# A change to a kernel

A Trainium2 kernel in raw Bass. Each change is traced through the code before it is run; then its result is given, and at the end why.

## The inputs

The reference program's inputs, by name, type and shape:

~~~text
L0_attn_normalized_resid_pre: float32 [16, 512, 128]
L0_attn_Qs: float32 [16, 128, 64]
L0_attn_Qbs: float32 [16, 64]
L0_attn_Ks: float32 [16, 128, 64]
L0_attn_Kbs: float32 [16, 64]
L0_attn_Vs: float32 [16, 128, 64]
L0_attn_Vbs: float32 [16, 64]
L0_attn_O: float32 [16, 64, 128]
L0_attn_Ob: float32 [128]
L0_ffn_w_gate: float32 [352, 128]
L0_ffn_w_up: float32 [352, 128]
L0_ffn_w_down: float32 [128, 352]
~~~

## The kernel

This version passes the check below. Parts that the changes do not touch are left out, as marked.

~~~python
import concourse.bass as bass
from concourse import mybir
from contextlib import ExitStack
def preln_block_kernel(nc, x, wq, bq, wk, bk, wv, bv, wo, bo, w_gate, w_up, w_down, out):
    f32, f32r, i32 = mybir.dt.float32, mybir.dt.float32r, mybir.dt.int32
    bf16 = mybir.dt.bfloat16
    ALU, ACT, AX = mybir.AluOpType, mybir.ActivationFunctionType, mybir.AxisListType
    NB, SEQ, D = x.shape
    NH, _, DH = wq.shape
    NI = w_gate.shape[0]
    P = 128
    NT = SEQ // P
    NPAIR = NH // 2
    HEADS, PAIRS, GROUPS, TILES = NB * NH, NB * NPAIR, NB * NH // 4, NB * NT
    ICH = [(a, min(P, NI - a)) for a in range(0, NI, P)]
    BLK = 16
    XBLK, HBLK = D // BLK, NI // BLK
    EPS, MASKED = 1e-5, -1e30
    ROUND = 1.5 * 2 ** 22
    SHRINK = 1 - 2.0 ** -22
    EXPONENT = 0x7F800000
    S_CHUNKS = [[(3, 0, 512)], [(2, 0, 384), (0, 384, 128)], [(1, 0, 256)]]
    T_CHUNKS = [[(0, 0, 512)], [(1, 0, 384), (3, 384, 128)], [(2, 0, 256)]]
    CHUNK_AT, CHUNK_LEN = [0, 512, 1024], [512, 512, 256]
    P_AT = {j: CHUNK_AT[c] + o for c, ch in enumerate(T_CHUNKS) for j, o, _ in ch}
    PLEN = sum(CHUNK_LEN)
    FIN, OPROJ, ZT, PV, SCORE, MAXT, MAXS, PROJ = 22, 23, 24, 25, 26, 30, 31, 33
    VPROJ, XT, XNORM, XSTAT, LOAD = 34, 35, 36, 37, 39
    FSTAT, FSCALE, FQUANT, FUP, FH1, FH2, FTR, FDOWN = 7, 6, 5, 4, 3, 2, 1, 0
    PERIOD = 2 * NH
    TURNS = NB // 2 - 1
    xv = x.rearrange("b (j p) d -> b p j d", p=P)
    ov = out.rearrange("b (j p) d -> (b j) p d", p=P)
    ctx = ExitStack()
    with ctx:
        def sb(name, shape, dt=f32):
            return ctx.enter_context(nc.sbuf_tensor(name, shape, dt))
        def sem(name):
            return ctx.enter_context(nc.semaphore(name))
        wq_in = sb("wq_in", [P, NH, DH])
        wk_in = sb("wk_in", [P, NH, DH])
        wv_in = sb("wv_in", [P, NH, DH])
        bq_row = sb("bq_row", [1, NH * DH])
        bk_row = sb("bk_row", [1, NH * DH])
        bv_row = sb("bv_row", [1, NH * DH])
        wo_sb = sb("wo_sb", [P, NPAIR, D])
        bo_col = sb("bo_col", [P, 1])
        wg_in = sb("wg_in", [P, len(ICH), D])
        wu_in = sb("wu_in", [P, len(ICH), D])
        wd_in = sb("wd_in", [P, NI])
        ident = sb("ident", [P, P])
        diff = sb("diff", [P, P])
        unit0 = sb("unit0", [1, P])
        mask = sb("mask", [P, SEQ], bf16)
        half_pow = sb("half_pow", [P, NT])
        qa = sb("qa", [P, P])
        ka = sb("ka", [P, P])
        a_hi = sb("a_hi", [P, NH, P], f32r)
        a_lo = sb("a_lo", [P, NH, P], f32r)
        va_hi = sb("va_hi", [P, NH * DH], f32r)
        va_lo = sb("va_lo", [P, NH * DH], f32r)
        wgT = sb("wgT", [P, NI])
        wuT = sb("wuT", [P, NI])
        wdT = sb("wdT", [P, len(ICH), D])
        x_in = sb("x_in", [P, 2, NT, D])
        xstat = sb("xstat", [P, NT, 6])
        xmv = sb("xmv", [P, NT, 2])
        xvar = sb("xvar", [P, NT])
        xrstd = sb("xrstd", [P, NT])
# ... lines 70 to 73 left out
        q_lo = sb("q_lo", [P, 8, SEQ], f32r)
        v1 = sb("v1", [P, 2, NT, NH, DH + 1])
        rowmax = sb("rowmax", [P, 2, 4 * NT])
        negmax = sb("negmax", [4 * NT, 2, P], f32r)
# ... lines 78 to 90 left out
        xqT = sb("xqT", [P, P])
        th = sb("th", [P, NI])
        ha = sb("ha", [P, NI])
        hh = sb("hh", [P, NI])
        hq = sb("hq", [P, NI])
        hqT = sb("hqT", [P, len(ICH), P])
        y_out = sb("y_out", [P, 2, D])
        q_max = sb("q_max", [P, HBLK])
        q_scale = sb("q_scale", [P, HBLK])
        q_rec = sb("q_rec", [P, HBLK])
        q_y = sb("q_y", [P, NI])
        q_e = sb("q_e", [P, NI])
        bank = [ctx.enter_context(nc.psum_tensor(f"bank{i}", [P, 512], f32)) for i in range(8)]
        s_bank, t_bank = bank[0:2], bank[2:4]
        aux, zb, acc = bank[4:6], bank[6], bank[7]
        passed = sem("passed")
        ld_w, ld_f = sem("ld_w"), sem("ld_f")
        consts_set, diff_set = sem("consts_set"), sem("diff_set")
        dve_set = sem("dve_set")
        prep_pe, prep_act, prep_dve = sem("prep_pe"), sem("prep_act"), sem("prep_dve")
        wquant = sem("wquant")
        x_loaded, x_stats, x_rstd, x_normed = sem("x_loaded"), sem("x_stats"), sem("x_rstd"), sem("x_normed")
        xt_done, xhi_done, xlo_done = sem("xt_done"), sem("xhi_done"), sem("xlo_done")
        v_done, v_taken = sem("v_done"), sem("v_taken")
        proj_done, qhi_done, qlo_done = sem("proj_done"), sem("qhi_done"), sem("qlo_done")
        s_done = [sem(f"s_done{c}") for c in range(3)]
        s_maxed = [sem(f"s_maxed{c}") for c in range(3)]
        maxt_done, neg_done, neg_placed = sem("maxt_done"), sem("neg_done"), sem("neg_placed")
        t_done = [sem(f"t_done{c}") for c in range(3)]
        exp_done = [sem(f"exp_done{c}") for c in range(3)]
        masked, pv_done, z_normed = sem("masked"), sem("pv_done"), sem("z_normed")
        zt_done, zt_taken, o_done, attn_taken = sem("zt_done"), sem("zt_taken"), sem("o_done"), sem("attn_taken")
        fin_done, x1_done = sem("fin_done"), sem("x1_done")
        f_stats, f_rstd, f_quant = sem("f_stats"), sem("f_rstd"), sem("f_quant")
        xqt_done, xqt_taken = sem("xqt_done"), sem("xqt_taken")
        gate_done, tanh_done, gate_taken = sem("gate_done"), sem("tanh_done"), sem("gate_taken")
        up_done, h_done, hquant = sem("up_done"), sem("h_done"), sem("hquant")
        ht_done, ht_taken, down_done, y_done = sem("ht_done"), sem("ht_taken"), sem("down_done"), sem("y_done")
        stored = [sem("stored0"), sem("stored1")]
        class Slot:
            def __init__(self, t, turn=None):
                self.t, self.turn = t, turn
            def due(self, lead, limit, every=1, phase=0):
                n = self.t + lead - phase
                if n % every:
                    return None
                k = n // every
                if self.turn is None and not 0 <= k < limit:
                    return None
                return k
            def n(self, k, every=1, each=1):
                if self.turn is None:
                    return each * k
                return self.turn * (each * PERIOD // every) + each * k
        def wait(eng, s, sm, k, every=1, each=1):
            if s.turn is None:
                if k > 0:
                    eng.wait_ge(sm, each * k)
            else:
                assert k > 0
                eng.wait_ge(sm, s.n(k, every, each))
        def wait_alone(eng, s, sm, k, every=1, each=1):
            wait(eng, s, sm, k, every, each)
            eng.sem_inc(passed, 1)
        def walk(eng, do):
            for t in range(-LOAD, 0):
                do(Slot(t))
            with eng.Fori(0, TURNS) as turn:
                for t in range(PERIOD):
                    do(Slot(t, turn))
            for t in range(TURNS * PERIOD, HEADS):
                do(Slot(t))
        def aux_users(s):
            users = []
            def add(kind, k, sm, every=1):
                if k is not None:
                    users.append((kind, k, sm, every))
            add("fin", s.due(FIN, NB, NH, NH - 1), x1_done, NH)
            add("xqT", s.due(FUP, TILES, 4), xqt_taken, 4)
            add("hqT", s.due(FTR, TILES, 4), ht_taken, 4)
            add("down", s.due(FDOWN, TILES, 4), y_done, 4)
            add("maxT", s.due(MAXT, GROUPS, 4, 3), neg_done, 4)
            add("xT", s.due(XT, NB, NH), xlo_done, NH)
            vc = s.due(VPROJ, NB * NH)
            if vc is not None and vc % NH < 2 * NT:
                add("v", vc // NH * 2 * NT + vc % NH, v_taken, 2)
            add("proj", s.due(PROJ, HEADS), qlo_done, 1)
            add("gate", s.due(FUP, TILES, 4), gate_taken, 4)
            add("up", s.due(FUP, TILES, 4), h_done, 4)
            add("zT", s.due(ZT, PAIRS, 2, 1), zt_taken, 2)
            return users
        aux_at, in_turn = {}, 0
# ... lines 183 to 189 left out
        assert in_turn % 2 == 0
        def aux_of(s, kind):
            return aux[aux_at[s.t, kind] % 2]
        def wait_aux_free(s, kind):
            at = aux_at[s.t, kind]
            if at < 2:
                return
            t, (_, k, sm, every) = users_seen[at - 2]
            if s.turn is None and 0 <= t < PERIOD:
                k += (TURNS - 1) * PERIOD // every
            wait(nc.tensor, s, sm, k + 1, every)
        block = ctx.enter_context(nc.Block())
        @block.sync
        def _(sp):
            sp.sem_inc(stored[0], 16)
            sp.sem_inc(stored[1], 16)
            for dst, src in ((wq_in, wq), (wk_in, wk), (wv_in, wv)):
                sp.dma_start(dst[:, :, :], src.rearrange("h d k -> d h k")).then_inc(ld_w, 16)
            for dst, src in ((bq_row, bq), (bk_row, bk), (bv_row, bv)):
                sp.dma_start(dst[:, :], src.rearrange("(o h) k -> o (h k)", o=1)).then_inc(ld_w, 16)
            sp.dma_start(wo_sb[:, :, :], wo.rearrange("(p a) k d -> (a k) p d", a=2)).then_inc(ld_w, 16)
            sp.dma_start(bo_col[:, :], bo.rearrange("(d o) -> d o", o=1)).then_inc(ld_w, 16)
            for dst, src in ((wg_in, w_gate), (wu_in, w_up)):
                for c, (a, m) in enumerate(ICH):
                    sp.dma_start(dst[0:m, c, :], src[a:a + m, :]).then_inc(ld_f, 16)
            sp.dma_start(wd_in[:, :], w_down).then_inc(ld_f, 16)
            def do(s):
                b = s.due(LOAD, NB, NH)
                if b is not None:
                    src = xv[b] if s.turn is None else xv[s.n(b, NH) & (NB - 1)]
                    wait_alone(sp, s, x1_done, b - 1, NH)
                    sp.dma_start(x_in[:, b % 2, :, :], src).then_inc(x_loaded, 16)
                g = s.due(MAXT, GROUPS, 4, 3)
                if g is not None:
                    wait_alone(sp, s, neg_done, g + 1, 4)
                    wait(sp, s, qlo_done, 4 * g + 4, 1)
                    at = 4 * (g % 2)
                    sp.dma_start(q_lo[0:1, at:at + 4, :].bitcast(f32),
                                 negmax[:, g % 2, :].bitcast(f32)).then_inc(neg_placed, 16)
                f = s.due(FDOWN, TILES, 4)
                if f is not None:
                    dst = ov[f] if s.turn is None else ov[s.n(f, 4)]
                    wait_alone(sp, s, y_done, f + 1, 4)
                    sp.dma_start(dst, y_out[:, f % 2, :]).then_inc(stored[f % 2], 16)
            walk(sp, do)
            sp.wait_ge(stored[0], 16 * (TILES // 2 + 1))
            sp.wait_ge(stored[1], 16 * (TILES // 2 + 1))
        @block.gpsimd
        def _(pool):
            nc.gpsimd.memset(ident[:, :], 1.0)
            nc.gpsimd.memset(half_pow[:, :], -0.5)
            nc.gpsimd.memset(unit0[:, :], 0.0)
            nc.gpsimd.memset(mask[:, :], 0.0)
            pool.drain()
            nc.gpsimd.memset(unit0[0:1, 0:1], 1.0)
            nc.gpsimd.affine_select(ident[:, :], ident[:, :], pattern=[[-1, P]], compare_op=ALU.is_equal,
                                    fill=0.0, base=0, channel_multiplier=1)
            nc.gpsimd.affine_select(mask[:, SEQ - P:SEQ], mask[:, SEQ - P:SEQ], pattern=[[-1, P]],
                                    compare_op=ALU.is_ge, fill=MASKED, base=0, channel_multiplier=1)
            pool.drain()
            nc.gpsimd.tensor_copy(diff[:, :], ident[:, :])
            pool.drain()
            nc.gpsimd.memset(diff[0:1, :], -1.0)
            pool.drain()
            nc.gpsimd.memset(diff[:, 0:1], 0.0)
            pool.drain()
            pool.sem_inc(consts_set, 1)
            def do(s):
                h = s.due(SCORE, HEADS)
                b = s.due(XSTAT, NB, NH)
                f = s.due(FSTAT, TILES, 4)
                if b is not None:
                    wait_alone(pool, s, x_stats, b + 1, NH)
                    nc.gpsimd.tensor_scalar(xvar[:, :], xmv[:, :, 1], EPS, None, ALU.add)
                    pool.drain()
                    nc.gpsimd.tensor_tensor(xrstd[:, :], xvar[:, :], half_pow[:, :], ALU.pow).then_inc(x_rstd, 1)
                if f is not None:
                    wait_alone(pool, s, f_stats, f + 1, 4)
                    nc.gpsimd.tensor_scalar(fvar[:, :], fmv[:, 1:2], EPS, None, ALU.add)
                    pool.drain()
                    nc.gpsimd.tensor_tensor(frstd[:, :], fvar[:, :], half_pow[:, 0:1], ALU.pow).then_inc(f_rstd, 1)
                if h is not None:
                    for c, chunk in enumerate(T_CHUNKS):
                        wait_alone(pool, s, exp_done[c], h + 1)
                        for j, _, _ in chunk:
                            blk = probs[:, h % 2, P_AT[j]:P_AT[j] + P]
                            last = nc.gpsimd.affine_select(blk, blk, pattern=[[1, P]], compare_op=ALU.is_ge,
                                                           fill=0.0, base=0, channel_multiplier=-1)
                    last.then_inc(masked, 1)
            walk(pool, do)
        @block.scalar
        def _(act):
            for p in range(NPAIR):
                act.wait_ge(prep_pe, 2 * p + 1)
                nc.scalar.activation(qa[:, :], s_bank[0][:, 0:P], ACT.Copy, scale=DH ** -0.5).then_inc(prep_act, 1)
                act.wait_ge(prep_pe, 2 * p + 2)
                nc.scalar.activation(a_hi[:, 2 * p, :], t_bank[0][:, 0:P], ACT.Copy)
                nc.scalar.activation(a_hi[:, 2 * p + 1, :], t_bank[1][:, 0:P], ACT.Copy).then_inc(prep_act, 1)
            for n in range(2):
                act.wait_ge(prep_pe, 2 * NPAIR + n + 1)
                nc.scalar.activation(va_hi[:, 512 * n:512 * n + 512], s_bank[n][:, :],
                                     ACT.Copy).then_inc(prep_act, 1)
            act.wait_ge(prep_pe, 2 * NPAIR + 3)
            nc.scalar.activation(wgT[:, :], t_bank[0][:, 0:NI], ACT.Copy)
            nc.scalar.activation(wuT[:, :], t_bank[1][:, 0:NI], ACT.Copy)
            for c, (a, m) in enumerate(ICH):
                last = nc.scalar.activation(wdT[0:m, c, :], acc[0:m, P * c:P * c + P], ACT.Copy)
            last.then_inc(prep_act, 1)
            def do(s):
                fd, ft = s.due(FUP, TILES, 4), s.due(FTR, TILES, 4)
                h = s.due(SCORE, HEADS)
                def exp(c):
                    if h is None:
                        return
                    wait(act, s, t_done[c], h + 1)
                    if c == 0:
                        wait(act, s, pv_done, h - 1)
                    at, m = CHUNK_AT[c], CHUNK_LEN[c]
                    nc.scalar.activation(probs[:, h % 2, at:at + m], t_bank[(3 * h + c) % 2][:, 0:m],
                                         ACT.Exp).then_inc(exp_done[c], 1)
                b = s.due(OPROJ, NB, NH, NH - 1)
                if fd is not None:
                    wait(act, s, xqt_done, fd + 1, 4)
                    wait(act, s, up_done, fd, 4)
                    nc.scalar.activation(xqT[:, :], aux_of(s, "xqT")[:, 0:P], ACT.Copy).then_inc(xqt_taken, 1)
                if ft is not None:
                    wait(act, s, ht_done, ft + 1, 4)
                    wait(act, s, down_done, ft, 4)
                    nc.scalar.activation(hqT[:, 0:2, :], aux_of(s, "hqT")[:, 0:2 * P], ACT.Copy)
                    m = ICH[2][1]
                    nc.scalar.activation(hqT[0:m, 2, :], aux_of(s, "hqT")[0:m, 2 * P:3 * P], ACT.Copy).then_inc(ht_taken, 1)
                exp(0)
                g = s.due(MAXT, GROUPS, 4, 3)
                if g is not None:
                    wait(act, s, maxt_done, g + 1, 4)
                    wait(act, s, neg_placed, g - 1, 4, 16)
                    nc.scalar.activation(negmax[:, g % 2, :], aux_of(s, "maxT")[0:4 * NT, 0:P], ACT.Copy,
                                         scale=-1.0).then_inc(neg_done, 1)
                xb = s.due(XT, NB, NH)
                if xb is not None:
                    wait(act, s, xt_done, xb + 1, NH)
                    wait(act, s, t_done[2], NH * (xb - 1))
                    nc.scalar.activation(x_hi[:, xb % 2, :], aux_of(s, "xT")[:, :], ACT.Copy).then_inc(xhi_done, 1)
                vc = s.due(VPROJ, NB * NH)
                if vc is not None and vc % NH < 2 * NT:
                    vb, c = vc // NH, vc % NH
                    wait(act, s, v_done, 2 * NT * vb + c + 1, 2)
                    if c == 0:
                        wait(act, s, pv_done, NH * (vb - 1))
                    j, n = c // 2, c % 2
                    nc.scalar.activation(v1[:, vb % 2, j, NH // 2 * n:NH // 2 * (n + 1), 0:DH],
                                         aux_of(s, "v")[:, :].rearrange("p (h k) -> p h k", k=DH),
                                         ACT.Copy).then_inc(v_taken, 1)
                hp = s.due(PROJ, HEADS)
                if hp is not None:
                    wait(act, s, proj_done, hp + 1)
                    wait(act, s, t_done[2], hp - 7)
                    nc.scalar.activation(q_hi[:, hp % 8, :], aux_of(s, "proj")[:, :], ACT.Copy).then_inc(qhi_done, 1)
                exp(1)
                if fd is not None:
                    wait(act, s, gate_done, fd + 1, 4)
                    wait(act, s, gate_taken, fd, 4)
                    nc.scalar.activation(th[:, :], aux_of(s, "gate")[:, 0:NI], ACT.Tanh, scale=0.5).then_inc(tanh_done, 1)
                exp(2)
                p = s.due(ZT, PAIRS, 2, 1)
                if p is not None:
                    wait(act, s, zt_done, p + 1, 2)
                    wait(act, s, o_done, p - 1, 2)
                    nc.scalar.activation(zT[:, p % 2, :], aux_of(s, "zT")[:, :], ACT.Copy).then_inc(zt_taken, 1)
                if b is not None:
                    wait(act, s, o_done, NPAIR * (b + 1), 2)
                    wait(act, s, fin_done, b, NH)
                    nc.scalar.activation(attnT[:, :], acc[:, :], ACT.Identity,
                                         bias=bo_col[:, 0:1]).then_inc(attn_taken, 1)
            walk(act, do)
        @block.vector
        def _(dve):
            def blocks(ap):
                return ap.rearrange("p (n k) -> p n k", k=BLK)
            def over_block(ap, m, nb):
                return ap.rearrange("p (n o) -> p n o", o=1).to_broadcast([m, nb, BLK])
            def fp4_scale(src, m, nb):
                nc.vector.tensor_reduce(q_max[0:m, 0:nb], blocks(src), AX.X, ALU.max, apply_absolute_value=True)
                dve.drain()
                nc.vector.tensor_scalar(q_scale[0:m, 0:nb], q_max[0:m, 0:nb], 1.0 / 6.0, 1e-12, ALU.mult, ALU.max)
                dve.drain()
                nc.vector.reciprocal(q_rec[0:m, 0:nb], q_scale[0:m, 0:nb])
                dve.drain()
            def fp4_units(src, m, nb):
                n = nb * BLK
                y, e = q_y[0:m, 0:n], q_e[0:m, 0:n]
                nc.vector.scalar_tensor_tensor(blocks(y), blocks(src), SHRINK,
                                               over_block(q_rec[0:m, 0:nb], m, nb), ALU.mult, ALU.mult)
                dve.drain()
                nc.vector.tensor_scalar(e.bitcast(i32), y.bitcast(i32), EXPONENT, None, ALU.bitwise_and)
                dve.drain()
                nc.vector.tensor_scalar(e, e, 1.0, None, ALU.max)
                dve.drain()
            def fp4_round(dst, m, nb):
                n = nb * BLK
                y, e = q_y[0:m, 0:n], q_e[0:m, 0:n]
                nc.vector.scalar_tensor_tensor(y, e, ROUND, y, ALU.mult, ALU.add)
                dve.drain()
                nc.vector.scalar_tensor_tensor(y, e, -ROUND, y, ALU.mult, ALU.add)
                dve.drain()
                return nc.vector.tensor_tensor(blocks(dst), blocks(y), over_block(q_scale[0:m, 0:nb], m, nb),
                                               ALU.mult)
            nc.vector.memset(xn[:, :, 0:1], 1.0)
            nc.vector.memset(v1[:, 0, :, :, DH:DH + 1], 1.0)
            nc.vector.memset(v1[:, 1, :, :, DH:DH + 1], 1.0).then_inc(dve_set, 1)
            dve.wait_ge(ld_f, 16 * (2 * len(ICH) + 1))
            for w in (wg_in, wu_in):
                for c, (a, m) in enumerate(ICH):
                    fp4_scale(w[0:m, c, :], m, XBLK)
                    fp4_units(w[0:m, c, :], m, XBLK)
                    fp4_round(w[0:m, c, :], m, XBLK)
                    dve.drain()
            fp4_scale(wd_in[:, :], P, HBLK)
            fp4_units(wd_in[:, :], P, HBLK)
            fp4_round(wd_in[:, :], P, HBLK).then_inc(wquant, 1)
            for p in range(NPAIR):
                dve.wait_ge(prep_pe, 2 * p + 1)
                dve.wait_ge(prep_act, 2 * p + 1)
                nc.vector.tensor_copy(ka[:, :], s_bank[0][:, P:2 * P]).then_inc(prep_dve, 1)
                dve.wait_ge(prep_act, 2 * p + 2)
                for a in range(2):
                    last = nc.vector.tensor_tensor(a_lo[:, 2 * p + a, :], t_bank[a][:, 0:P],
                                                   a_hi[:, 2 * p + a, :].bitcast(f32), ALU.subtract)
                last.then_inc(prep_dve, 1)
            for n in range(2):
                dve.wait_ge(prep_act, 2 * NPAIR + n + 1)
                nc.vector.tensor_tensor(va_lo[:, 512 * n:512 * n + 512], s_bank[n][:, :],
                                        va_hi[:, 512 * n:512 * n + 512].bitcast(f32),
                                        ALU.subtract).then_inc(prep_dve, 1)
            def do(s):
                h = s.due(MAXS, HEADS)
                def row_max(c):
                    if h is None:
                        return
                    g = h // 4
                    if c == 0 and h % 4 == 0:
                        wait(dve, s, maxt_done, g - 1, 4)
                    wait_alone(dve, s, s_done[c], h + 1)
                    for i, at, m in S_CHUNKS[c]:
                        col = NT * (h % 4) + i
                        last = nc.vector.tensor_tensor_reduce(
                            out=junk[:, h % 2, i, 0:m], in0=s_bank[(3 * h + c) % 2][:, at:at + m],
                            in1=mask[:, SEQ - m:SEQ], scale=1.0, scalar=-3e38, op0=ALU.add, op1=ALU.max,
                            accum_out=rowmax[:, g % 2, col:col + 1])
                    last.then_inc(s_maxed[c], 1)
# ... lines 440 to 453 left out
                if b is not None:
                    wait(dve, s, fin_done, b + 1, NH)
                    nc.vector.tensor_tensor(x1[:, b % 2, :, :], aux_of(s, "fin")[:, :].rearrange("p (j d) -> p j d", d=D),
                                            x_in[:, b % 2, :, :], ALU.add).then_inc(x1_done, 1)
                f = s.due(FDOWN, TILES, 4)
                if f is not None:
                    wait(dve, s, down_done, f + 1, 4)
                    wait(dve, s, stored[f % 2], f // 2 + 1, 8, 16)
                    nc.vector.tensor_tensor(y_out[:, f % 2, :], aux_of(s, "down")[:, 0:D], x1[:, f // NT % 2, f % NT, :],
                                            ALU.add).then_inc(y_done, 1)
                row_max(1)
                fq, f1, f2 = s.due(FQUANT, TILES, 4), s.due(FH1, TILES, 4), s.due(FH2, TILES, 4)
# ... lines 466 to 470 left out
                if f2 is not None:
                    wait(dve, s, ht_done, f2, 4)
                    fp4_round(hq[:, :], P, HBLK).then_inc(hquant, 1)
                hp = s.due(PROJ, HEADS)
                if hp is not None:
                    wait(dve, s, qhi_done, hp + 1)
                    nc.vector.tensor_tensor(q_lo[:, hp % 8, :], aux_of(s, "proj")[:, :], q_hi[:, hp % 8, :].bitcast(f32),
                                            ALU.subtract).then_inc(qlo_done, 1)
                b = s.due(XT, NB, NH)
                if b is not None:
                    wait(dve, s, xhi_done, b + 1, NH)
                    nc.vector.tensor_tensor(x_lo[:, b % 2, :], aux_of(s, "xT")[:, :], x_hi[:, b % 2, :].bitcast(f32),
                                            ALU.subtract).then_inc(xlo_done, 1)
                row_max(2)
                f = s.due(FUP, TILES, 4)
# ... lines 486 to 511 left out
                if fs is not None:
                    wait(dve, s, f_rstd, fs + 1, 4)
                    nc.vector.tensor_scalar(fn[:, :], x1[:, fs // NT % 2, fs % NT, :], fmv[:, 0:1], frstd[:, 0:1],
                                            ALU.subtract, ALU.mult)
                    dve.drain()
                    fp4_scale(fn[:, :], P, XBLK)
                if fq is not None:
                    wait(dve, s, xqt_done, fq, 4)
                    fp4_round(xq[:, :], P, XBLK).then_inc(f_quant, 1)
                if f1 is not None:
                    fp4_units(hh[:, :], P, HBLK)
                f = s.due(FSTAT, TILES, 4)
                if f is not None:
                    if f % NT == 0:
                        wait(dve, s, x1_done, f // NT + 1, NH)
                    nc.vector.bn_stats(fstat[:, :], x1[:, f // NT % 2, f % NT, :])
                    dve.drain()
                    nc.vector.bn_aggr(fmv[:, :], fstat[:, :]).then_inc(f_stats, 1)
            walk(dve, do)
        @block.tensor
        def _(pe):
            def split3(dst, st, mv, first=True):
                nc.tensor.matmul(dst, st[0], mv[0], start=True, stop=False)
                nc.tensor.matmul(dst, st[0], mv[1], start=False, stop=False)
                return nc.tensor.matmul(dst, st[1], mv[0], start=False, stop=True)
            pe.wait_ge(ld_w, 16 * 8)
            pe.wait_ge(consts_set, 1)
            for p in range(NPAIR):
                if p:
                    pe.wait_ge(prep_dve, 2 * p - 1)
                for w, row, at in ((wq_in, bq_row, 0), (wk_in, bk_row, P)):
                    nc.tensor.matmul(s_bank[0][:, at:at + P], w[:, 2 * p:2 * p + 2, :], diff[:, :],
                                     start=True, stop=False)
                    last = nc.tensor.matmul(s_bank[0][:, at:at + P], row[0:1, P * p:P * p + P], unit0[0:1, :],
                                            start=False, stop=True)
                last.then_inc(prep_pe, 1)
                pe.wait_ge(prep_dve, 2 * p + 1)
                for a in range(2):
                    last = nc.tensor.matmul(t_bank[a][:, 0:P], qa[DH * a:DH * a + DH, :],
                                            ka[DH * a:DH * a + DH, :], start=True, stop=True)
                last.then_inc(prep_pe, 1)
            for n in range(2):
                nc.tensor.matmul(s_bank[n][:, :], diff[:, :], wv_in[:, NH // 2 * n:NH // 2 * (n + 1), :],
                                 start=True, stop=False)
                nc.tensor.matmul(s_bank[n][:, :], unit0[0:1, :], bv_row[0:1, 512 * n:512 * n + 512],
                                 start=False, stop=True).then_inc(prep_pe, 1)
            pe.wait_ge(prep_dve, 2 * NPAIR)
            pe.wait_ge(wquant, 1)
            for w, dst in ((wg_in, t_bank[0]), (wu_in, t_bank[1])):
                for c, (a, m) in enumerate(ICH):
                    nc.tensor.transpose(dst[:, a:a + m], w[0:m, c, :], ident[0:m, 0:m])
            for c, (a, m) in enumerate(ICH):
                last = nc.tensor.transpose(acc[0:m, P * c:P * c + P], wd_in[:, a:a + m], ident[:, :])
            last.then_inc(prep_pe, 1)
            pe.wait_ge(prep_act, 2 * NPAIR + 3)
            pe.wait_ge(prep_dve, 2 * NPAIR + 2)
            pe.wait_ge(dve_set, 1)
            def do(s):
                hs, ht, hp, hv = (s.due(n, HEADS) for n in (MAXS, SCORE, PROJ, PV))
                def max_scores(c):
                    if hs is None:
                        return
                    b = hs // NH % 2
                    if c == 0:
                        wait(pe, s, qhi_done, hs + 1)
                        wait(pe, s, s_maxed[1], hs)
                    if c == 1:
                        wait(pe, s, s_maxed[2], hs)
                    if c == 2:
                        wait(pe, s, s_maxed[0], hs + 1)
                    for i, at, m in S_CHUNKS[c]:
                        last = nc.tensor.matmul(s_bank[(3 * hs + c) % 2][:, at:at + m],
                                                q_hi[:, hs % 8, P * i:P * i + P], x_hi[:, b, 0:m],
                                                start=True, stop=True)
                    last.then_inc(s_done[c], 1)
# ... lines 587 to 604 left out
                def values(tiles):
# ... lines 606 to 610 left out
                        wait(pe, s, z_normed, hv)
                        if hv % NH == 0:
                            wait(pe, s, v_taken, 2 * NT * (hv // NH + 1), 2)
                    for i in tiles:
                        for j in range(i + 1):
                            at = P_AT[j] + P * (i - j)
                            last = nc.tensor.matmul(zb[:, (DH + 1) * i:(DH + 1) * (i + 1)],
                                                    probs[:, hv % 2, at:at + P], v1[:, b, j, hv % NH, :],
                                                    start=(j == 0), stop=(j == i))
                    if tiles[-1] == NT - 1:
                        last.then_inc(pv_done, 1)
                fd, ft, fy = s.due(FUP, TILES, 4), s.due(FTR, TILES, 4), s.due(FDOWN, TILES, 4)
                max_scores(0)
                b = s.due(FIN, NB, NH, NH - 1)
                if b is not None:
                    wait(pe, s, attn_taken, b + 1, NH)
                    wait_aux_free(s, "fin")
                    for j in range(NT):
                        last = nc.tensor.transpose(aux_of(s, "fin")[:, P * j:P * j + P], attnT[:, P * j:P * j + P], ident[:, :])
                    last.then_inc(fin_done, 1)
                scores(0)
                if fd is not None:
                    wait(pe, s, f_quant, fd + 1, 4)
                    wait_aux_free(s, "xqT")
                    nc.tensor.transpose(aux_of(s, "xqT")[:, 0:P], xq[:, :], ident[:, :]).then_inc(xqt_done, 1)
                if ft is not None:
                    wait(pe, s, hquant, ft + 1, 4)
                    wait_aux_free(s, "hqT")
                    for c, (a, m) in enumerate(ICH):
                        last = nc.tensor.transpose(aux_of(s, "hqT")[0:m, P * c:P * c + P], hq[:, a:a + m], ident[:, :])
                    last.then_inc(ht_done, 1)
                if fy is not None:
# ... lines 643 to 650 left out
                if g is not None:
                    wait(pe, s, s_maxed[1], 4 * g + 4)
                    wait(pe, s, s_maxed[2], 4 * g + 4)
                    wait_aux_free(s, "maxT")
                    nc.tensor.transpose(aux_of(s, "maxT")[0:4 * NT, 0:P], rowmax[:, g % 2, :], ident[:, :]).then_inc(maxt_done, 1)
                b = s.due(XT, NB, NH)
                if b is not None:
# ... lines 658 to 680 left out
                if fd is not None:
                    wait(pe, s, xqt_taken, fd + 1, 4)
                    wait_aux_free(s, "gate")
                    nc.tensor.matmul(aux_of(s, "gate")[:, 0:NI], xqT[:, :], wgT[:, :], start=True, stop=True).then_inc(gate_done, 1)
                values([0, 1, 2])
                if fd is not None:
                    wait_aux_free(s, "up")
                    nc.tensor.matmul(aux_of(s, "up")[:, 0:NI], xqT[:, :], wuT[:, :], start=True, stop=True).then_inc(up_done, 1)
                scores(2)
                values([3])
# ... lines 691 to 698 left out
                if p is not None:
                    wait(pe, s, zt_taken, p + 1, 2)
                    if p % NPAIR == 0:
                        wait(pe, s, attn_taken, p // NPAIR, NH)
                    nc.tensor.matmul(acc[:, :], wo_sb[:, p % NPAIR, :], zT[:, p % 2, :], start=(p % NPAIR == 0),
                                     stop=(p % NPAIR == NPAIR - 1)).then_inc(o_done, 1)
            walk(pe, do)
_INS = ['L0_attn_normalized_resid_pre', 'L0_attn_Qs', 'L0_attn_Qbs', 'L0_attn_Ks', 'L0_attn_Kbs', 'L0_attn_Vs',
        'L0_attn_Vbs', 'L0_attn_O', 'L0_attn_Ob', 'L0_ffn_w_gate', 'L0_ffn_w_up', 'L0_ffn_w_down']
def kernel(**inputs):
# ... lines 709 to 714 left out
    for name in _INS:
        a = _np.ascontiguousarray(inputs[name])
        arrays[f"in_{name}"] = a
        args.append(nc.dram_tensor(f"in_{name}", a.shape, _mybir.dt.from_np(a.dtype), kind="ExternalInput").ap())
    shape = inputs[_INS[0]].shape
    args.append(nc.dram_tensor("out_x", shape, _mybir.dt.float32, kind="ExternalOutput").ap())
# ... lines 721 to 723 left out
~~~

## The check

Each version is built for the chip and then run in the instruction-level simulator with its race detector on. The run must end, and the outputs must be finite and agree with the reference within bounds. A version can fail by a data race, a semaphore race, a deadlock, NaN or inf, wrong values, a read of memory that it has not written, or a refusal by the build. The simulator fills memory that was never written with NaN and refuses most reads of bytes that still belong to an earlier tile. The race detector takes semaphore waits and drains, with what follows from them, as order. Queue order serves between TensorE's matmuls and transposes, except in the row-tile case below; on another engine it does not order a compute instruction's write after an earlier compute instruction's read, whatever the distance. It also counts as data races, when nothing orders them, two engines on one PSUM bank and 32-partition quadrant, reads included; two matmuls from different row tiles of one tiling mode into one bank and quadrant; and two Pool instructions in which different Q7 cores both read or both write the same 16 partitions, the cores being counted from each operand's start partition. A wait on an engine's compute instruction covers its earlier compute instructions. Most reads of SBUF or PSUM bytes last written under another tensor's name are refused, padding included.

## Change 1, to the kernel above

~~~diff
--- before.py
+++ after.py
@@ -27,6 +27,7 @@
     FIN, OPROJ, ZT, PV, SCORE, MAXT, MAXS, PROJ = 22, 23, 24, 25, 26, 30, 31, 33
     VPROJ, XT, XNORM, XSTAT, LOAD = 34, 35, 36, 37, 39
     FSTAT, FSCALE, FQUANT, FUP, FH1, FH2, FTR, FDOWN = 7, 6, 5, 4, 3, 2, 1, 0
+    WQUANT, WT = -16, -8
     PERIOD = 2 * NH
     TURNS = NB // 2 - 1
     xv = x.rearrange("b (j p) d -> b p j d", p=P)
@@ -53,8 +54,8 @@
         unit0 = sb("unit0", [1, P])
         mask = sb("mask", [P, SEQ], bf16)
         half_pow = sb("half_pow", [P, NT])
-        qa = sb("qa", [P, P])
-        ka = sb("ka", [P, P])
+        qa = sb("qa", [P, 2, P])
+        ka = sb("ka", [P, 2, P])
         a_hi = sb("a_hi", [P, NH, P], f32r)
         a_lo = sb("a_lo", [P, NH, P], f32r)
         va_hi = sb("va_hi", [P, NH * DH], f32r)
@@ -107,8 +108,10 @@
         ld_w, ld_f = sem("ld_w"), sem("ld_f")
         consts_set, diff_set = sem("consts_set"), sem("diff_set")
         dve_set = sem("dve_set")
-        prep_pe, prep_act, prep_dve = sem("prep_pe"), sem("prep_act"), sem("prep_dve")
-        wquant = sem("wquant")
+        qk_done, qa_set, ka_set = sem("qk_done"), sem("qa_set"), sem("ka_set")
+        am_done, ahi_set, alo_set = sem("am_done"), sem("ahi_set"), sem("alo_set")
+        vw_done, vahi_set, valo_set = sem("vw_done"), sem("vahi_set"), sem("valo_set")
+        wquant, wt_done, wt_taken = sem("wquant"), sem("wt_done"), sem("wt_taken")
         x_loaded, x_stats, x_rstd, x_normed = sem("x_loaded"), sem("x_stats"), sem("x_rstd"), sem("x_normed")
         xt_done, xhi_done, xlo_done = sem("xt_done"), sem("xhi_done"), sem("xlo_done")
         v_done, v_taken = sem("v_done"), sem("v_taken")
@@ -165,6 +168,9 @@
             def add(kind, k, sm, every=1):
                 if k is not None:
                     users.append((kind, k, sm, every))
+            if s.t == WT:
+                for n, kind in enumerate(("wg", "wu", "wd")):
+                    add(kind, n, wt_taken)
             add("fin", s.due(FIN, NB, NH, NH - 1), x1_done, NH)
             add("xqT", s.due(FUP, TILES, 4), xqt_taken, 4)
             add("hqT", s.due(FTR, TILES, 4), ht_taken, 4)
@@ -279,22 +285,22 @@
             walk(pool, do)
         @block.scalar
         def _(act):
-            for p in range(NPAIR):
-                act.wait_ge(prep_pe, 2 * p + 1)
-                nc.scalar.activation(qa[:, :], s_bank[0][:, 0:P], ACT.Copy, scale=DH ** -0.5).then_inc(prep_act, 1)
-                act.wait_ge(prep_pe, 2 * p + 2)
-                nc.scalar.activation(a_hi[:, 2 * p, :], t_bank[0][:, 0:P], ACT.Copy)
-                nc.scalar.activation(a_hi[:, 2 * p + 1, :], t_bank[1][:, 0:P], ACT.Copy).then_inc(prep_act, 1)
+            for p in range(NPAIR + 1):
+                if p < NPAIR:
+                    act.wait_ge(qk_done, p + 1)
+                    if p >= 2:
+                        act.wait_ge(am_done, p - 1)
+                    nc.scalar.activation(qa[:, p % 2, :], s_bank[p % 2][:, 0:P], ACT.Copy,
+                                         scale=DH ** -0.5).then_inc(qa_set, 1)
+                if p >= 1:
+                    act.wait_ge(am_done, p)
+                    nc.scalar.activation(a_hi[:, 2 * p - 2:2 * p, :],
+                                         t_bank[(p - 1) % 2][:, 0:2 * P].rearrange("p (h f) -> p h f", f=P),
+                                         ACT.Copy).then_inc(ahi_set, 1)
             for n in range(2):
-                act.wait_ge(prep_pe, 2 * NPAIR + n + 1)
+                act.wait_ge(vw_done, n + 1)
                 nc.scalar.activation(va_hi[:, 512 * n:512 * n + 512], s_bank[n][:, :],
-                                     ACT.Copy).then_inc(prep_act, 1)
-            act.wait_ge(prep_pe, 2 * NPAIR + 3)
-            nc.scalar.activation(wgT[:, :], t_bank[0][:, 0:NI], ACT.Copy)
-            nc.scalar.activation(wuT[:, :], t_bank[1][:, 0:NI], ACT.Copy)
-            for c, (a, m) in enumerate(ICH):
-                last = nc.scalar.activation(wdT[0:m, c, :], acc[0:m, P * c:P * c + P], ACT.Copy)
-            last.then_inc(prep_act, 1)
+                                     ACT.Copy).then_inc(vahi_set, 1)
             def do(s):
                 fd, ft = s.due(FUP, TILES, 4), s.due(FTR, TILES, 4)
                 h = s.due(SCORE, HEADS)
@@ -307,6 +313,14 @@
                     at, m = CHUNK_AT[c], CHUNK_LEN[c]
                     nc.scalar.activation(probs[:, h % 2, at:at + m], t_bank[(3 * h + c) % 2][:, 0:m],
                                          ACT.Exp).then_inc(exp_done[c], 1)
+                if s.t == WT:
+                    for n, (kind, dst) in enumerate((("wg", wgT), ("wu", wuT))):
+                        act.wait_ge(wt_done, n + 1)
+                        nc.scalar.activation(dst[:, :], aux_of(s, kind)[:, 0:NI], ACT.Copy).then_inc(wt_taken, 1)
+                    act.wait_ge(wt_done, 3)
+                    for c, (a, m) in enumerate(ICH):
+                        last = nc.scalar.activation(wdT[0:m, c, :], aux_of(s, "wd")[0:m, P * c:P * c + P], ACT.Copy)
+                    last.then_inc(wt_taken, 1)
                 b = s.due(OPROJ, NB, NH, NH - 1)
                 if fd is not None:
                     wait(act, s, xqt_done, fd + 1, 4)
@@ -397,31 +411,33 @@
             nc.vector.memset(xn[:, :, 0:1], 1.0)
             nc.vector.memset(v1[:, 0, :, :, DH:DH + 1], 1.0)
             nc.vector.memset(v1[:, 1, :, :, DH:DH + 1], 1.0).then_inc(dve_set, 1)
-            dve.wait_ge(ld_f, 16 * (2 * len(ICH) + 1))
-            for w in (wg_in, wu_in):
-                for c, (a, m) in enumerate(ICH):
-                    fp4_scale(w[0:m, c, :], m, XBLK)
-                    fp4_units(w[0:m, c, :], m, XBLK)
-                    fp4_round(w[0:m, c, :], m, XBLK)
-                    dve.drain()
-            fp4_scale(wd_in[:, :], P, HBLK)
-            fp4_units(wd_in[:, :], P, HBLK)
-            fp4_round(wd_in[:, :], P, HBLK).then_inc(wquant, 1)
-            for p in range(NPAIR):
-                dve.wait_ge(prep_pe, 2 * p + 1)
-                dve.wait_ge(prep_act, 2 * p + 1)
-                nc.vector.tensor_copy(ka[:, :], s_bank[0][:, P:2 * P]).then_inc(prep_dve, 1)
-                dve.wait_ge(prep_act, 2 * p + 2)
-                for a in range(2):
-                    last = nc.vector.tensor_tensor(a_lo[:, 2 * p + a, :], t_bank[a][:, 0:P],
-                                                   a_hi[:, 2 * p + a, :].bitcast(f32), ALU.subtract)
-                last.then_inc(prep_dve, 1)
+            for p in range(NPAIR + 1):
+                if p < NPAIR:
+                    dve.wait_ge(qa_set, p + 1)
+                    if p >= 2:
+                        dve.wait_ge(am_done, p - 1)
+                    nc.vector.tensor_copy(ka[:, p % 2, :], s_bank[p % 2][:, P:2 * P]).then_inc(ka_set, 1)
+                if p >= 1:
+                    dve.wait_ge(ahi_set, p)
+                    nc.vector.tensor_tensor(a_lo[:, 2 * p - 2:2 * p, :],
+                                            t_bank[(p - 1) % 2][:, 0:2 * P].rearrange("p (h f) -> p h f", f=P),
+                                            a_hi[:, 2 * p - 2:2 * p, :].bitcast(f32),
+                                            ALU.subtract).then_inc(alo_set, 1)
             for n in range(2):
-                dve.wait_ge(prep_act, 2 * NPAIR + n + 1)
+                dve.wait_ge(vahi_set, n + 1)
                 nc.vector.tensor_tensor(va_lo[:, 512 * n:512 * n + 512], s_bank[n][:, :],
                                         va_hi[:, 512 * n:512 * n + 512].bitcast(f32),
-                                        ALU.subtract).then_inc(prep_dve, 1)
+                                        ALU.subtract).then_inc(valo_set, 1)
+            pieces = [(m, w[0:m, c, :], XBLK) for w in (wg_in, wu_in) for c, (a, m) in enumerate(ICH)]
+            pieces.append((P, wd_in[:, :], HBLK))
             def do(s):
+                if s.turn is None and 0 <= s.t - WQUANT < len(pieces):
+                    m, w, nb = pieces[s.t - WQUANT]
+                    dve.wait_ge(ld_f, 16 * len(pieces))
+                    dve.drain()
+                    fp4_scale(w, m, nb)
+                    fp4_units(w, m, nb)
+                    fp4_round(w, m, nb).then_inc(wquant, 1)
                 h = s.due(MAXS, HEADS)
                 def row_max(c):
                     if h is None:
@@ -530,41 +546,40 @@
             walk(dve, do)
         @block.tensor
         def _(pe):
-            def split3(dst, st, mv, first=True):
+            def split3(dst, st, mv):
                 nc.tensor.matmul(dst, st[0], mv[0], start=True, stop=False)
                 nc.tensor.matmul(dst, st[0], mv[1], start=False, stop=False)
                 return nc.tensor.matmul(dst, st[1], mv[0], start=False, stop=True)
             pe.wait_ge(ld_w, 16 * 8)
             pe.wait_ge(consts_set, 1)
-            for p in range(NPAIR):
-                if p:
-                    pe.wait_ge(prep_dve, 2 * p - 1)
-                for w, row, at in ((wq_in, bq_row, 0), (wk_in, bk_row, P)):
-                    nc.tensor.matmul(s_bank[0][:, at:at + P], w[:, 2 * p:2 * p + 2, :], diff[:, :],
-                                     start=True, stop=False)
-                    last = nc.tensor.matmul(s_bank[0][:, at:at + P], row[0:1, P * p:P * p + P], unit0[0:1, :],
-                                            start=False, stop=True)
-                last.then_inc(prep_pe, 1)
-                pe.wait_ge(prep_dve, 2 * p + 1)
-                for a in range(2):
-                    last = nc.tensor.matmul(t_bank[a][:, 0:P], qa[DH * a:DH * a + DH, :],
-                                            ka[DH * a:DH * a + DH, :], start=True, stop=True)
-                last.then_inc(prep_pe, 1)
+            for p in range(NPAIR + 1):
+                if p < NPAIR:
+                    if p >= 2:
+                        pe.wait_ge(qa_set, p - 1)
+                        pe.wait_ge(ka_set, p - 1)
+                    for w, row, at in ((wq_in, bq_row, 0), (wk_in, bk_row, P)):
+                        nc.tensor.matmul(s_bank[p % 2][:, at:at + P], w[:, 2 * p:2 * p + 2, :], diff[:, :],
+                                         start=True, stop=False)
+                        last = nc.tensor.matmul(s_bank[p % 2][:, at:at + P], row[0:1, P * p:P * p + P],
+                                                unit0[0:1, :], start=False, stop=True)
+                    last.then_inc(qk_done, 1)
+                if p >= 1:
+                    pe.wait_ge(qa_set, p)
+                    pe.wait_ge(ka_set, p)
+                    if p >= 3:
+                        pe.wait_ge(alo_set, p - 2)
+                    for a in range(2):
+                        last = nc.tensor.matmul(t_bank[(p - 1) % 2][:, P * a:P * a + P],
+                                                qa[DH * a:DH * a + DH, (p - 1) % 2, :],
+                                                ka[DH * a:DH * a + DH, (p - 1) % 2, :], start=True, stop=True)
+                    last.then_inc(am_done, 1)
             for n in range(2):
                 nc.tensor.matmul(s_bank[n][:, :], diff[:, :], wv_in[:, NH // 2 * n:NH // 2 * (n + 1), :],
                                  start=True, stop=False)
                 nc.tensor.matmul(s_bank[n][:, :], unit0[0:1, :], bv_row[0:1, 512 * n:512 * n + 512],
-                                 start=False, stop=True).then_inc(prep_pe, 1)
-            pe.wait_ge(prep_dve, 2 * NPAIR)
-            pe.wait_ge(wquant, 1)
-            for w, dst in ((wg_in, t_bank[0]), (wu_in, t_bank[1])):
-                for c, (a, m) in enumerate(ICH):
-                    nc.tensor.transpose(dst[:, a:a + m], w[0:m, c, :], ident[0:m, 0:m])
-            for c, (a, m) in enumerate(ICH):
-                last = nc.tensor.transpose(acc[0:m, P * c:P * c + P], wd_in[:, a:a + m], ident[:, :])
-            last.then_inc(prep_pe, 1)
-            pe.wait_ge(prep_act, 2 * NPAIR + 3)
-            pe.wait_ge(prep_dve, 2 * NPAIR + 2)
+                                 start=False, stop=True).then_inc(vw_done, 1)
+            pe.wait_ge(alo_set, NPAIR)
+            pe.wait_ge(valo_set, 2)
             pe.wait_ge(dve_set, 1)
             def do(s):
                 hs, ht, hp, hv = (s.due(n, HEADS) for n in (MAXS, SCORE, PROJ, PV))
@@ -620,6 +635,18 @@
                     if tiles[-1] == NT - 1:
                         last.then_inc(pv_done, 1)
                 fd, ft, fy = s.due(FUP, TILES, 4), s.due(FTR, TILES, 4), s.due(FDOWN, TILES, 4)
+                if s.t == WT:
+                    pe.wait_ge(wquant, 2 * len(ICH) + 1)
+                    for kind, w in (("wg", wg_in), ("wu", wu_in)):
+                        wait_aux_free(s, kind)
+                        for c, (a, m) in enumerate(ICH):
+                            last = nc.tensor.transpose(aux_of(s, kind)[:, a:a + m], w[0:m, c, :], ident[0:m, 0:m])
+                        last.then_inc(wt_done, 1)
+                    wait_aux_free(s, "wd")
+                    for c, (a, m) in enumerate(ICH):
+                        last = nc.tensor.transpose(aux_of(s, "wd")[0:m, P * c:P * c + P], wd_in[:, a:a + m],
+                                                   ident[:, :])
+                    last.then_inc(wt_done, 1)
                 max_scores(0)
                 b = s.due(FIN, NB, NH, NH - 1)
                 if b is not None:
~~~

### Trace

1. The diff, hunk by hunk.
- Constants `WQUANT, WT = -16, -8`, both prologue slots.
- `qa`, `ka` grow to `[P, 2, P]`, indexed by `p % 2`.
- `prep_pe/act/dve` give way to `qk_done`, `qa_set`, `ka_set`, `am_done`, `ahi_set`, `alo_set`, `vw_done`, `vahi_set`, `valo_set`, `wt_done`, `wt_taken`.
- `aux_users` gains "wg", "wu", "wd" at slot `WT`, released by `wt_taken`.
- ScalarE prep is skewed by one pair; it reads `s_bank[p % 2]` and both heads from one `t_bank`.
- ScalarE copies of `wgT`, `wuT`, `wdT` move to slot -8 and read aux banks.
- VectorE prep is skewed likewise; weight quantisation moves into slots -16 onward, one piece per slot.
- TensorE: `split3` loses an unused argument; prep is skewed; the two `qa`·`ka` matmuls write one bank at columns `P * a`.
- TensorE weight transposes move to slot -8, into aux banks.

2. Shapes. `va_hi` is filled in two pieces of 512, so NH·DH = 1024. The pair slice `w[:, 2 * p:2 * p + 2, :]` gives P output partitions, so DH = 64, NH = 16, NPAIR = 8. The code uses `ICH[2]` and `hqT[:, 0:2, :]`, so `len(ICH)` = 3 and `len(pieces)` = 7, which equals the old `2 * len(ICH) + 1`. SBUF grows by 2 × 512 B per partition, too little to sum.

3. `s_bank` in prep. Can TensorE overwrite a bank still being read, or both readers meet on it? Trip p=0 writes bank 0, p=1 writes bank 1, with no earlier reader. Trip p=2 rewrites bank 0 after `qa_set >= 1` and `ka_set >= 1`; p=7 rewrites bank 1 after both reach 6, covering pair 5. ScalarE reads columns 0:128 after `qk_done >= p + 1`; VectorE reads 128:256 after `dve.wait_ge(qa_set, p + 1)`, so it follows ScalarE and, through it, the matmuls. The V matmuls come after trip p=8, which waits `qa_set >= 8`, `ka_set >= 8`; both banks are free by then. The second group's `start=True` clears bits only after the first group has finished, as matmuls complete in program order. Closed.

4. `qa`/`ka` slots. The write for pair p lands in slot `p % 2`, last read by the matmuls of pair p−2, whose increment brings `am_done` to p−1. Both engines have `wait_ge(am_done, p - 1)` for p ≥ 2: p=2 waits 1, p=7 waits 6. The reads at trip p use slot `(p - 1) % 2` after `qa_set >= p` and `ka_set >= p`. Both directions are ordered.

5. `t_bank` against its readers. Trip p=1 writes `t_bank[0]`, p=2 `t_bank[1]`, p=3 `t_bank[0]` again after `alo_set >= 1`, p=8 `t_bank[1]` after `alo_set >= 6`, the read of trip p=6. VectorE's read waits `ahi_set >= p`, so ScalarE's read precedes it and `alo_set` covers both. No cycle arises: TensorE at p=1 needs `qa_set`, `ka_set` = 1, which need only `qk_done` = 1; ScalarE at p=2 needs `qk_done` = 3 and `am_done` = 1, both issued without `ahi_set`.

6. The two matmuls inside one trip. The lines are
`nc.tensor.matmul(t_bank[(p - 1) % 2][:, P * a:P * a + P], qa[DH * a:DH * a + DH, (p - 1) % 2, :], ka[DH * a:DH * a + DH, (p - 1) % 2, :], ...)`.
At p=1, a=0: operands on partitions 0–63, output `t_bank[0]` columns 0:128, partitions 0–127. At a=1: operands on partitions 64–127, output `t_bank[0]` columns 128:256, partitions 0–127. Are these different row tiles in one bank and quadrant? The Trainium skill, "TensorE: Matmul & The Clock Gate", states that the row of the tile position follows the partition at which the operands start, and that matmuls in distinct row groups run concurrently. So a=0 sits at row 0 and a=1 at row 64, both with 64 rows, one tiling mode. Both outputs span all four quadrants of one 2 KiB bank. The loop holds no wait or drain between them; the increment `last.then_inc(am_done, 1)` comes only after the second. The Trainium skill, "PSUM — Partial Sum Buffer", states that different row tiles cannot access one bank at the same time, that software must synchronise them, and that a different address in the same bank and quadrant still collides. The old code wrote `t_bank[a]`, one bank per row tile, and that separation is gone. The check excludes exactly this case from TensorE queue order. The pair is a data race on every trip from p=1 to p=8.

7. Removed waits. The old `prep_act >= 2 * NPAIR + 3` before the walk covered `a_hi`, `va_hi` and the transposed weights. Now `alo_set >= 8` and `valo_set >= 2` imply `ahi_set` = 8 and `vahi_set` = 2. TensorE has no explicit wait on `wt_taken` at the gate matmul that reads `wgT`. Its first gate matmul is at slot −FUP = −4 and waits `xqt_taken >= 1`, a ScalarE instruction of slot −4, later than the copies of slot −8; a wait on an engine's compute instruction covers its earlier compute instructions. `wdT` is first read at slot 0, later still.

8. Quantisation at slots −16 to −10. `ld_f` receives 3 + 3 + 1 = 7 DMAs, and the wait is 16 · 7 = 112, the full count. The scratch `q_max`, `q_scale`, `q_y`, `q_e` is shared: `dve.drain()` opens each piece, ordering it after the previous `fp4_round`. The first FFN use of the scratch is at slot −FSCALE = −6, where `dve.drain()` precedes `fp4_scale`. `wquant` reaches 7 at slot −10, and TensorE waits `2 * len(ICH) + 1` = 7 at slot −8.

9. Aux banks at slot −8. `s.t == WT` holds once, since loop and tail slots have t ≥ 0. The users are ordered wg, wu, wd on TensorE and ScalarE alike, ahead of the slot's other users. "wd" reuses the bank of "wg" and waits `wt_taken >= 0 + 1`; the next two users wait 2 and 3. ScalarE increments `wt_taken` three times, after `wt_done` 1, 2, 3. "wg" waits on a user of slot −9, which does not depend on slot −8. Three more users shift the parity of all later banks; lines 183 to 189, which build `aux_at`, are left out, and so are parts of `scores` and `values`, so nothing is concluded from them. Output widths are NI ≤ 384 and 3 · 128 = 384 columns, inside a bank.

10. Weighing. Steps 3, 4, 5, 7 and 8 close on printed waits, and step 9 closes as far as the printed lines go. Step 6 does not close: the row-0 and row-64 matmuls write `t_bank[0]` back to back at prep trip p=1, before the walk begins, on every schedule. No printed operand breaks a build rule: the `rearrange` views of PSUM keep dim 0 as the partition. The forecast is that the race detector stops on this pair first, as a PSUM bank conflict between row tiles.

Verdict before the run: it fails with a data race (chance of passing: 4 in 100).

### Result

The version failed with a data race.

~~~text
PsumBankConflict: PSUM bank conflict (core 0): PE WRITE(bank2) and the earlier PE WRITE(bank2) both use PSUM bank 2, partitions 0-31, and nothing orders them: the earlier instruction is PE instruction #9 and engine PE is only synchronized with PE instructions through #4. PSUM collision: two Tensor Engine matmuls from different row tiles (stationary operands at SBUF partitions 0 and 64, tiling mode 64x128) write the same PSUM bank quadrant (partitions 0-127 and 0-127) without ordering. The PE array runs different row tiles of one tiling mode concurrently; on trn2 this is NRT error 1004 (PSUM_COLLISION) at 4 or more fp32 columns per matmul and silently wrong sums at 1-2 columns.
Prior Instruction I-4801 :  PE Matmult wait:S[ka_set]>=1 out=[dt.float32@bank2_set:[[512, 128], [1, 128]]] in=[dt.float32@ka_set:[[256, 64], [1, 128]], dt.float32@qa_set:[[256, 64], [1, 128]]] start_tensor_calc=True stop_tensor_calc=True tile_size=(64, 128) tile_position=(0, 0) 
Current Instruction I-4802 :  PE Matmult out=[dt.float32@bank2_set+128:[[512, 128], [1, 128]]] in=[dt.float32@ka_set+16384:[[256, 64], [1, 128]], dt.float32@qa_set+16384:[[256, 64], [1, 128]]] start_tensor_calc=True stop_tensor_calc=True tile_size=(64, 128) tile_position=(64, 0)  update:S[am_done]++1
~~~

## Trying a fix

Step 6 found this fault: bank2 is `t_bank[0]`, I-4801 is a=0 at tile_position (0, 0), and I-4802 is a=1 at (64, 0), output +128. PE instruction #9 has no completion wait before its successor, so one must separate them.

~~~diff
--- before.py
+++ after.py
@@ -111,4 +111,5 @@
         qk_done, qa_set, ka_set = sem("qk_done"), sem("qa_set"), sem("ka_set")
         am_done, ahi_set, alo_set = sem("am_done"), sem("ahi_set"), sem("alo_set")
+        am_half = sem("am_half")
         vw_done, vahi_set, valo_set = sem("vw_done"), sem("vahi_set"), sem("valo_set")
         wquant, wt_done, wt_taken = sem("wquant"), sem("wt_done"), sem("wt_taken")
@@ -573,4 +574,7 @@
                                                 qa[DH * a:DH * a + DH, (p - 1) % 2, :],
                                                 ka[DH * a:DH * a + DH, (p - 1) % 2, :], start=True, stop=True)
+                        if a == 0:
+                            last.then_inc(am_half, 1)
+                            pe.wait_ge(am_half, p)
                     last.then_inc(am_done, 1)
             for n in range(2):
~~~

At trip p the a=0 matmul brings `am_half` to p, and TensorE waits for p before a=1, so the row tiles cannot overlap. Reuse two trips later stays behind `alo_set`, and `am_done` still counts pairs. The wait depends only on an instruction already issued, so it adds no deadlock. One more semaphore is used. The remaining risk is a second fault in the moved weight work or in left-out aux bank lines. Chance of passing: 88 in 100.

The patched version passed the check.

The run confirms that waiting for `am_half` to reach `p` orders each a=0 matmul before a=1, and that no second fault stops the check; the patched version was not run on a chip. The patch cures the fault and keeps both heads in one bank with one read per engine. It gives up any overlap of the two row tiles within a pair. The printed loop holds the only pair of matmuls that needed it.

## Why change 1 failed

The deciding rule is in the Trainium skill, "PSUM — Partial Sum Buffer": two matmuls from different row tiles of one tiling mode must not write one bank and quadrant unordered. The check does not count queue order as order there. Before the change `t_bank[a]` protected these lines, with one bank per row tile. A chip would be harmed too: that page reports error 1004 from 4 fp32 columns per matmul upward, and these write 128 (this version on a chip: not run).

The trace in hindsight. Step 6 decided it, and it holds: the bank, the trip, the row positions and the columns all agree with the message.

Step 9 leaned on the left-out lines that build `aux_at` when it said "wd" reuses the bank of "wg". Step 7 placed the first read of `wdT` at slot 0, and step 8 the first FFN use of the scratch at slot −6, from the lead constants, without the left-out lines; slot −4 of step 7 follows from the printed `s.due(FUP, TILES, 4)`. The failing run stopped in the prep, before any of these.

The patched version differs only in one semaphore and its wait between the two matmuls. Its pass therefore bears out, for the simulator only, that the waits of steps 3, 4, 5, 7 and 8 suffice beside that wait, and that the parity shift left open in step 9 does no harm. The trace named no second fault.

To carry over. When a change packs two matmul outputs into one PSUM bank and quadrant, compare the start partitions of their operands: different row tiles of one tiling mode need separate banks or quadrants, or a wait or an explicit drain between them, even at disjoint columns.
